# A change to a kernel

A Trainium2 kernel in raw Bass. Each change is traced through the code before it is run; then its result is given, and at the end why.

## The inputs

From the reference program:

~~~python
kernel_name = 'mk_gnn_resnorm_d4_gnn_r8_9682b7'
~~~

The reference program's inputs, by name, type and shape:

~~~text
x: float32 [12500, 128]
src: int32 [200000]
dst: int32 [200000]
L0_gnn_Wl1: float32 [128, 128]
L0_gnn_bl1: float32 [128]
L0_gnn_Wr1: float32 [128, 128]
L0_gnn_br1: float32 [128]
L0_gnn_att1: float32 [128]
L0_gnn_bias1: float32 [128]
L0_gnn_Wl2: float32 [128, 128]
L0_gnn_bl2: float32 [128]
L0_gnn_Wr2: float32 [128, 128]
L0_gnn_br2: float32 [128]
L0_gnn_att2: float32 [128]
L0_gnn_bias2: float32 [128]
L1_gnn_w_weight: float32 [128, 128]
L1_gnn_w_bias: float32 [128]
L1_gnn_a_weight: float32 [256]
L1_gnn_a_bias: float32 [1]
L1_gnn_trans_weight: float32 [128, 256]
L1_gnn_trans_bias: float32 [128]
L1_gnn_ln_gamma: float32 [128]
L1_gnn_ln_beta: float32 [128]
L2_gnn_W1: float32 [1, 256]
L2_gnn_b1: float32 [1]
L2_gnn_W2: float32 [128, 128]
L2_gnn_b2: float32 [128]
L2_gnn_w_ih: float32 [384, 128]
L2_gnn_w_hh: float32 [384, 128]
L2_gnn_b_ih: float32 [384]
L2_gnn_b_hh: float32 [384]
L3_gnn_W_src: float32 [128, 128]
L3_gnn_W_dst: float32 [128, 128]
L3_gnn_attn: float32 [8, 16]
L3_gnn_W_out: float32 [128, 128]
L3_gnn_b_out: float32 [128]
L3_gnn_gamma: float32 [128]
L3_gnn_beta: float32 [128]
~~~

## The kernel

This version passes the check below. Parts that the changes do not touch are left out, as marked.

~~~python
from contextlib import ExitStack
import concourse.bass as bass
from concourse import mybir
F32 = mybir.dt.float32
BF16 = mybir.dt.bfloat16
I32 = mybir.dt.int32
ALU = mybir.AluOpType
ACT = mybir.ActivationFunctionType
AX = mybir.AxisListType
P = 128
NEG = -1.0e30
SLOPE = 0.2
LN_EPS = 1e-5
G = 16
U = 4
# ... lines 16 to 21 stand in the diff
NBB = 7
HALVES = ((0, 4), (4, NBB))
def view(ap, free):
    return bass.AP(ap.tensor, ap.offset, [tuple(ap.ap[0])] + [tuple(f) for f in free])
class Turn:
    def __init__(self, n, j=None, per=U):
        self.n, self.j, self.per = n, j, per
    def runs(self, lag, of):
        return self.j is not None or 0 <= self.n - lag < of
    def slot(self, lag=0, slots=U):
        return (self.n - lag) % slots
    def number(self):
        return self.n if self.j is None else self.j * self.per + self.n
class Signal:
    def __init__(self, sem, each, base):
        self.sem, self.each, self.base = sem, each, base
    def at(self, it, k=0, lag=0):
        if isinstance(it, int):
            it = Turn(it)
        value = self.base + self.each * (it.n - lag) + k + 1
        if it.j is None:
            return (self.sem, value) if it.n >= lag else None
        return self.sem, it.j * (self.each * it.per) + value
class Landing:
    def __init__(self, sems, dmas, base):
        self.sems, self.gain, self.base = sems, 16 * dmas, base
    def sem(self, it, lag=0):
        n = it if isinstance(it, int) else it.n
        return self.sems[(n - lag) % len(self.sems)]
    def at(self, it, lag=0):
        if isinstance(it, int):
            it = Turn(it)
        value = self.base + self.gain * ((it.n - lag) // len(self.sems) + 1)
        if it.j is None:
            return (self.sem(it, lag), value) if it.n >= lag else None
        return self.sem(it, lag), it.j * (self.gain * it.per // len(self.sems)) + value
class Counts:
    def __init__(self, new):
        self.new, self.sems, self.spent = new, {}, {}
    def sem(self, name):
        if name not in self.sems:
            self.sems[name], self.spent[name] = self.new(name), 0
        return self.sems[name]
    def events(self, name, each, n):
        sem = self.sem(name)
        base = self.spent[name]
        self.spent[name] += each * n
        return Signal(sem, each, base)
    def landing(self, name, slots, dmas, n):
        assert n % slots == 0
        sems = [self.sem(f"{name}{k}") for k in range(slots)]
        base = self.spent[f"{name}0"]
        for k in range(slots):
            self.spent[f"{name}{k}"] += 16 * dmas * (n // slots)
        return Landing(sems, dmas, base)
class Chain:
    def __init__(self, sem):
        self.sem, self.n = sem, 0
    def did(self, ins):
        ins.then_inc(self.sem, 1)
        self.n += 1
        return self.so_far()
    def so_far(self):
        return (self.sem, self.n) if self.n else None
class On:
    def __init__(self, eng, anchor):
        self.eng, self.anchor = eng, anchor
    def wait_ge(self, point):
        if point is not None:
            self.eng.wait_ge(*point)
    def hold_ge(self, point):
        if point is not None:
            self.eng.wait_ge(*point)
            if not isinstance(point[1], int):
                self.eng.sem_inc(self.anchor, 1)
def long_turns(eng, n, depth, turn, per):
    assert (n - PEEL) % per == 0 and per % U == 0
    for i in range(PEEL):
        turn(Turn(i))
    with eng.Fori(0, (n - PEEL) // per) as j:
        for u in range(per):
            turn(Turn(PEEL + u, j, per))
    for i in range(n, n + depth):
        turn(Turn(i))
def turns(eng, n, depth, turn, ahead=0):
    assert ahead <= U
    end = n - U if ahead else n
    for i in range(PEEL):
        turn(Turn(i))
    with eng.Fori(PEEL // U, end // U) as j:
        for u in range(U):
            turn(Turn(u, j))
    for i in range(end, n + depth):
        turn(Turn(i))
def build(nc, a, out):
    N = a["x"].shape[0]
    T = a["src"].shape[0]
    NB = -(-N // P)
    T_REAL = a["t_real"]
    SC = -(-(T_REAL + NB) // P)
    S = SC * P
    NG = S // G
    assert T == S and NG % U == 0 and NB % NBB == 0
    GC = P // G
    NBT = NB // NBB
    def dram(name, shape, dt=F32):
        return nc.dram_tensor(name, shape, dt).ap()
    ET = 5 * G
    edge_tab = dram("edge_tab", (NG, P, ET))
    onehot_tab = dram("onehot_tab", (3, S * P), BF16)
    source_tab = dram("source_tab", (4, S * P), BF16)
    step_tab = dram("step_tab", (S, 3 * P + 2))
    col_tab = dram("col_tab", (3 * SC, P))
    RC = 2 * G
    R1, R8 = RC + 2 * G + 1, RC + 8 * (3 * G + 1)
    row_tab1 = dram("row_tab1", (NG, R1))
    row_tab8 = dram("row_tab8", (NG, R8))
    gather_a = dram("gather_a", (NB * P, P))
    gather_b = dram("gather_b", (NB * P, P))
    gather_c = dram("gather_c", (NB * P, P))
    scatter_s = [dram(f"scatter_s{k}", (NB * P + P, XW)) for k in range(NSUM)]
    gather_s2 = dram("gather_s2", (NB * P, P + 1))
    res = [dram(f"residual{n}", (NB * P, P)) for n in range(2)]
    with ExitStack() as ctx:
        counts = Counts(lambda name: ctx.enter_context(nc.semaphore(name)))
        anchor = counts.sem("wait_anchor")
        def sb(name, shape, dt=F32):
            return ctx.enter_context(nc.sbuf_tensor(name, shape, dt))
        bank = [ctx.enter_context(nc.psum_tensor(f"bank{n}", [P, 512], F32)) for n in range(8)]
        zeros = sb("zeros", [P, 6 * XW])
        ident = sb("ident", [P, P])
        iota = sb("iota", [P, P])
# ... lines 154 to 159 stand in the diff
        rows = sb("rows", [P, U, G, XW])
        lrelu = sb("lrelu", [P, 2, CH * P])
        oh_t = sb("oh_t", [P, 2, CH * P])
        oh_e = sb("oh_e", [P, 8, P])
        xw = sb("xw", [P, 2, CH * AW])
        edge_sb = sb("edge_sb", [P, U, ET])
        oh_ws = sb("oh_ws", [6, 2 * P], BF16)
        dump_row = sb("dump_row", [P, 1])
        oh_rows = sb("oh_rows", [5, U, G * P], BF16)
        step_sb = sb("step_sb", [P, U, 3 * P + 2])
        row_sb = sb("row_sb", [1, U, R8])
        param = sb("param", [P, 12 * P])
        att = sb("att", [P, P])
        logit = sb("logit", [P, P])
        masked = sb("masked", [P, 2, P])
        seg_fwd = sb("seg_fwd", [P, P])
        seg_max = sb("seg_max", [P, P])
        run_max = sb("run_max", [P, P])
        shifted = sb("shifted", [P, P])
        weight = sb("weight", [P, 2, P])
        minus_w = sb("minus_w", [P, 2, G])
        rescale = sb("rescale", [P, 2, P])
        decay_m = sb("decay_m", [P, P])
        carry = sb("carry", [1, 8 * (G + 1)])
        carry_in = sb("carry_in", [1, 8 * (G + 1)])
        cin_row = sb("cin_row", [1, P])
        cin = sb("cin", [P, 5])
        later = sb("later", [1, P])
        later_row = sb("later_row", [1, P])
        acc_tmp = sb("acc_tmp", [P, 2, AW])
        stats = sb("stats", [P, NBB, 6])
        moments = sb("moments", [P, NBB, 2])
        rstd = sb("rstd", [P, 2, NBB])
        norm_in = sb("norm_in", [P, 2, 2 * NBB])
        norm_by = sb("norm_by", [P, 2, 2 * NBB])
        recip = sb("recip", [P, 8 * NBB])
        col3 = sb("col3", [P, 3 * SC])
        tcoli = sb("tcoli", [P, SC], I32)
        hT_own = sb("hT", [P, 2 * CH * P])
        big1 = agg[:, :, :].rearrange("p a b -> p (a b)")
        big2 = dst_side[:, :, :].rearrange("p a b -> p (a b)")
        pool_rows = rows[:, :, :, :].rearrange("p a b c -> p (a b c)")
        agg_flat, dst_flat = big1, big2
        dst_parts = big2[:, 1:].bitcast(BF16).rearrange("p (n k) -> p n k", k=2)
        node_tile = lambda n: pool_rows[:, n * NBB * P:(n + 1) * NBB * P]
        tile3 = lambda n: node_tile(n).rearrange("p (b f) -> p b f", b=NBB)
        flat3 = lambda x: x[:, :, :].rearrange("p a b -> p (a b)")
        oh_node = lambda c: oh_t[:, c, :] if c < 2 else hT_own[:, (c - 2) * CH * P:(c - 1) * CH * P]
        hT = [hT_own, flat3(oh_t)[:, 0:NBB * P]]
        wcol = lambda n, k=1: param[:, n * P:(n + k) * P]
        bias3 = lambda n: view(wcol(n), [(0, NBB), (1, P)])
        nodes = lambda t: agg[:, t * NBB:(t + 1) * NBB, 0:P]
        def row_bcast(x, off=0, n=P):
            return bass.AP(x.tensor, x.offset + off, [(0, P), (1, n)])
        def one_col(x, off=0):
            return bass.AP(x.tensor, x.offset + off, [(1, P), (1, 1)])
        def one_value(x):
            return bass.AP(x.tensor, 0, [(0, P), (1, 1)])
        def blocks(ap2d, t):
            return ap2d[t * NBB * P:(t + 1) * NBB * P, :].rearrange("(b p) f -> p b f", p=P)
        consts_in = counts.sem("constants_in")
        first_in = counts.sem("first_nodes_in")
        prep_dve = Chain(counts.sem("prep_vector"))
        key_spread = counts.events("key_spread", 1, SC)
        key_spread_pe = counts.events("key_in_rows", 1, SC)
        key_copied = counts.events("key_copied", 1, SC)
        first_tiles = counts.events("tile_numbers", 1, 1)
        dst_in = [counts.landing("tile_dst_in", 2, 1, 2), counts.landing("later_dst_in", 1, SC - 2, 1)]
        dst_of = lambda c: dst_in[0].at(c) if c < 2 else dst_in[1].at(0)
        cols_made = counts.events("columns_made", 1, 1)
        src_in = counts.landing("tile_src_in", 2, 1, SC + SC % 2)
        step_made = counts.events("step_rows_made", 1, SC)
        onehot_made = counts.events("onehot_rows_made", 1, SC)
        source_made = counts.events("source_rows_made", 1, SC)
        step_saved = counts.landing("step_rows_saved", 2, 1, SC + SC % 2)
        onehot_saved = counts.landing("onehot_rows_saved", 2, 1, SC + SC % 2)
        source_saved = counts.landing("source_rows_saved", 2, 1, SC + SC % 2)
        tile_turned = counts.events("tile_turned", 1, SC)
        edges_made = counts.events("edge_columns_made", 1, SC)
        edge_saved = counts.sem("edge_table_saved")
# ... lines 240 to 437 left out
            own.did(e.tensor_copy(row8[:, 0:RC], row1[:, 0:RC]))
            own.did(e.tensor_copy(view(row8[:, RC:], [(G + 1, 8), (1, G + 1)]), view(row1[:, RC:], [(0, 8), (1, G + 1)])))
            e.tensor_copy(view(row8[:, RC + 8 * (G + 1):], [(G, 8), (1, G)]), view(row1[:, RC + G + 1:], [(0, 8), (1, G)])
                          ).then_inc(row_made.sem, 1)
        def dve_prep_tile(e, c):
            w, own, t = On(e, anchor), prep_dve, tile_set(c)
            w.wait_ge(own.so_far())
            w.wait_ge(dst_of(c))
            own.did(e.tensor_copy(t["d"], dst_all[:, c * P:(c + 1) * P]))
            w.wait_ge(src_in.at(c))
            own.did(e.tensor_copy(t["s"], t["si"]))
            w.wait_ge(own.so_far())
            own.did(e.tensor_scalar(t["rel"], t["d"], b128[:, c:c + 1], float(P), ALU.subtract, ALU.min))
            w.wait_ge(own.so_far())
            own.did(e.tensor_scalar(t["rel"], t["rel"], -1.0, None, ALU.max))
            w.wait_ge(step_saved.at(c, lag=2))
            own.did(e.memset(t["st"][:, 0:P + 1], NEG))
            w.wait_ge(own.so_far())
            own.did(e.tensor_tensor(t["st"][:, 1:P], t["d"][:, 1:P], t["d"][:, 0:P - 1], ALU.not_equal))
            own.did(e.tensor_scalar(t["st"][:, P + 1:2 * P + 1], t["d"], t["d"][:, 0:1], NEG, ALU.not_equal, ALU.mult))
            own.did(e.tensor_copy(t["st"][:, 2 * P + 1:2 * P + 2], t["rel"][:, 0:1]))
            own.did(e.tensor_scalar(t["st"][:, 2 * P + 2:3 * P + 2], t["d"], t["d"][:, P - 1:P], NEG, ALU.not_equal, ALU.mult))
            w.wait_ge(own.so_far())
            e.tensor_scalar(t["st"][:, 1:P], t["st"][:, 1:P], NEG, None, ALU.mult).then_inc(step_made.sem, 1)
            own.did(e.tensor_tensor(t["sq"], t["rel"], t["rel"], ALU.mult))
            w.wait_ge(own.so_far())
            own.did(e.tensor_copy(t["sqi"], t["sq"]))
            w.wait_ge(own.so_far())
            own.did(e.tensor_single_scalar(t["sqi"], t["sqi"], 255, ALU.bitwise_and))
            w.wait_ge(own.so_far())
            own.did(e.tensor_copy(t["lo"], t["sqi"]))
            w.wait_ge(onehot_saved.at(c, lag=2))
            own.did(e.tensor_copy(t["hl"][:, 2 * P:3 * P], t["rel"]))
            w.wait_ge(own.so_far())
            own.did(e.tensor_tensor(t["hl"][:, 0:P], t["sq"], t["lo"], ALU.subtract))
            w.wait_ge(own.so_far())
            e.tensor_copy(t["hl"][:, P:2 * P], t["lo"]).then_inc(onehot_made.sem, 1)
            own.did(e.tensor_single_scalar(t["qi"], t["si"], 7, ALU.arith_shift_right))
            w.wait_ge(own.so_far())
            own.did(e.tensor_copy(t["q"], t["qi"]))
            w.wait_ge(own.so_far())
            own.did(e.scalar_tensor_tensor(t["r"], t["q"], -float(P), t["s"], ALU.mult, ALU.add))
            w.wait_ge(own.so_far())
            own.did(e.tensor_tensor(t["rr"], t["r"], t["r"], ALU.mult))
            w.wait_ge(own.so_far())
            own.did(e.tensor_copy(t["rri"], t["rr"]))
            w.wait_ge(own.so_far())
            own.did(e.tensor_single_scalar(t["rri"], t["rri"], 255, ALU.bitwise_and))
            w.wait_ge(own.so_far())
            own.did(e.tensor_copy(t["rlo"], t["rri"]))
            w.wait_ge(source_saved.at(c, lag=2))
            own.did(e.tensor_copy(t["sl"][:, 2 * P:3 * P], t["r"]))
            own.did(e.tensor_scalar(t["sl"][:, 3 * P:4 * P], t["q"], float(P), None, ALU.mult))
            w.wait_ge(own.so_far())
            own.did(e.tensor_tensor(t["sl"][:, 0:P], t["rr"], t["rlo"], ALU.subtract))
            w.wait_ge(own.so_far())
            e.tensor_copy(t["sl"][:, P:2 * P], t["rlo"]).then_inc(source_made.sem, 1)
            es = edge_stage[:, c * GC:(c + 1) * GC, :]
            part = lambda n: es[:, :, n * G:(n + 1) * G]
            ps = lambda n: bank[c % 2][:, n * P:(n + 1) * P].rearrange("p (g k) -> p g k", k=G)
            mt = mtmp.rearrange("p (g k) -> p g k", k=G)
            w.wait_ge(tile_turned.at(c))
            own.did(e.tensor_copy(part(0).bitcast(I32), ps(1)))
            own.did(e.tensor_copy(part(1), ps(0)))
            own.did(e.tensor_scalar(part(2), ps(0), 0.0, NEG, ALU.is_lt, ALU.mult))
            own.did(e.tensor_scalar(mt, ps(0), P - 0.5, NEG, ALU.is_gt, ALU.mult))
            own.did(e.tensor_copy(part(3), ps(1)))
            own.did(e.tensor_copy(part(4), ps(2)))
            w.wait_ge(own.so_far())
            e.tensor_tensor(part(2), part(2), mt, ALU.add).then_inc(edges_made.sem, 1)
        class Edges:
            def __init__(self, src_rows, heads, vector, saved):
                self.src_rows, self.heads, self.vector, self.saved = src_rows, heads, vector, saved
                self.RW, self.hw, self.aw = heads * G, P // heads, AW if heads > 1 else XW
                self.width = P if vector else P + 1
                self.FC0 = RC + heads * (G + 1)
                self.FL0 = RC + heads * (2 * G + 1)
                self.SW = 3 * P + 2 if heads > 1 else 2 * P + 2
                self.rw = R8 if heads > 1 else R1
                self.row_tab = row_tab8 if heads > 1 else row_tab1
# ... lines 518 to 528 stand in the diff
                    self.sloped, self.larger, self.scored, self.summed = four("sloped"), four("larger"), four("times_att"), four("logits")
                else:
                    self.split, self.added = counts.events("scores_in_parts", 5, 1), one("parts_added")
                    self.score, self.leaky = one("scores"), one("scores_sloped")
                if self.wide:
                    self.scaled, self.scaled_ones, self.half = four("scaled_rows"), four("scaled_ones"), one("old_sums_scaled")
                    self.later = one("maxima_of_later_steps")
                    self.later_row, self.run_first = one("later_maxima_row"), one("maxima_up_to_step")
                self.onehot_e = four("onehot_by_edge") if self.wide else each("weighted_onehot")
                self.block, self.acc = four("block_sums"), each("sums_added")
                self.to_steps, self.lasts, self.carried = one("logits_to_steps"), one("lasts_to_row"), one("carry_to_steps")
                self.to_edges, self.to_nodes = one("maxima_to_edges"), one("factors_to_nodes")
                self.decay, self.exps, self.minus = one("decay"), one("weights"), one("minus_weights")
                self.rescaled, self.fwd, self.back = one("rescale"), one("maxima_forward"), one("maxima_back")
                self.kept, self.row, self.carry, self.cin_row = one("carry_kept"), one("row_copied"), one("carry_made"), one("carry_row")
                self.cin, self.run, self.drop, self.shifted = one("carry_in"), one("running_maxima"), one("drop"), one("shifted")
                self.less, self.factors = one("decay_less_one"), one("decay_by_node")
                self.masked = one("masked")
                self.zeroing, self.zeroed = [], None
            def w_last(self, it, lag, c):
                return self.onehot_e.at(it, c if self.wide else c * CH + CH - 1, lag)
        def sum_bank(g):
            return bank[(1, 4, 5)[g // 2 % 3]]
        def same_bank_last(g):
            return 2 * [p for p in range(G // 2) if sum_bank(2 * p) is sum_bank(g)][-1] + 1
        def offsets(e, engine, it, lag, at, unit):
            _, v = nc.values_load_multi_w_load_instructions(
                row_sb[0:1, it.slot(lag), at:at + G].bitcast(I32), engines=[engine], min_val=0, max_val=(NB - 1) * unit,
                skip_runtime_bounds_check_because="the blocks are clamped to NB - 1 where the table is made")
            return v
        def sp_edges(e, L):
            w = On(e, anchor)
            def turn(it):
                u, i = it.slot(), it.number()
                w.hold_ge(L.acc.at(it, G - 1, lag=U))
                w.hold_ge(L.tab.at(it, lag=U))
                e.dma_start(edge_sb[:, u, :], edge_tab[bass.ds(i, 1), :, :].rearrange("o p k -> (o p) k")).then_inc(L.tab.sem(it), 16)
                e.dma_start(oh_rows[0:3, u, :], onehot_tab[:, bass.ds(i * (G * P), G * P)]).then_inc(L.tab.sem(it), 16)
                e.dma_start(row_sb[0:1, u, 0:L.rw], L.row_tab[bass.ds(i, 1), :]).then_inc(L.tab.sem(it), 16)
                for hd in range(L.heads):
                    e.dma_start(step_sb[hd * G:(hd + 1) * G, u, 0:L.SW], step_tab[bass.ds(i * G, G), 0:L.SW]).then_inc(L.tab.sem(it), 16)
                if it.j is None:
                    for table, z0, z1 in L.zeroing[it.n::PEEL]:
                        e.dma_start(table[z0 * P:z1 * P, :].rearrange("(p b) f -> p (b f)", p=P), zeros[:, 0:(z1 - z0) * XW]
                                    ).then_inc(L.zeroed, 16)
            turns(e, NG, 0, turn)
        def pool_edges(e, L):
            w = On(e, anchor)
            w.wait_ge(L.opened.at(0))
            def turn(it):
                u = it.slot()
# ... lines 580 to 588 stand in the diff
            turns(e, NG, 0, turn)
        def pe_edges(e, L):
            w = On(e, anchor)
            w.wait_ge(L.opened.at(0))
            RW = L.RW
            lt, st, rt_ = bank[6][0:RW, 0:P], bank[6][:, P:P + RW], bank[6][:, P:P + RW]
            y1, y2 = bank[6][0:1, 2 * P:2 * P + RW], bank[6][0:RW, 3 * P:3 * P + 1]
            y0, y3 = bank[6][0:1, 0:RW], bank[6][0:RW, 3 * P + 1:3 * P + 2]
            def distances(it, c, lag):
                if c == 0:
                    w.hold_ge(L.tab.at(it, lag=lag))
                w.wait_ge(L.onehot_t.at(it, c - 1, lag) if c else L.onehot_t.at(it, NCH - 1, lag + 1))
                e.matmul(bank[0][:, :], oh_w[:, :], oh_rows[:, it.slot(lag), c * CH * P:(c + 1) * CH * P],
                         start=True, stop=True).then_inc(L.dist.sem, 1)
            def side(it, c, at):
                w.wait_ge(L.onehot_t.at(it, c))
                if L.vector:
                    w.wait_ge(L.gat[c].at(it))
                    w.wait_ge(L.larger.at(it, c - 2) if c >= 2 else L.larger.at(it, c + 2, lag=1))
                elif c == 0:
                    w.wait_ge(L.split.at(0, 4))
                    w.wait_ge(L.added.at(it, lag=2))
                for k in range(CH):
                    g = c * CH + k
                    oh = oh_node(c)[:, k * P:(k + 1) * P] if L.vector else oh_node(c).bitcast(BF16)[:, k * P:(k + 1) * P]
                    if L.vector:
                        o = bank[2 + c % 2][:, k * P:(k + 1) * P]
                        e.matmul(o, oh, dst_flat[:, bass.ds(at[g], P)], start=True, stop=False)
                        e.matmul(o, ident[:, :], rows[:, it.slot(), g, 0:P], start=False, stop=True).then_inc(L.side.sem, 1)
                    else:
                        o = bank[2 + it.slot(0, 2)][:, 4 * g:4 * g + 4].rearrange("p (a b) -> p a b", b=2)
                        e.matmul(o, oh, dst_parts[:, bass.ds(at[g], 2), :], start=True, stop=True).then_inc(L.side.sem, 1)
            def block_sums(it, g):
                if L.wide:
                    if g % CH == 0:
                        w.wait_ge(L.onehot_e.at(it, g // CH, lag=2))
                        w.wait_ge(L.scaled.at(it, g // CH, lag=2))
                        w.wait_ge(L.scaled_ones.at(it, g // CH, lag=2))
                else:
                    w.wait_ge(L.onehot_e.at(it, g, lag=2))
                if g % 2 == 0:
                    w.wait_ge(L.acc.at(it, g - 5, lag=2) if g >= 6 else L.acc.at(it, same_bank_last(g), lag=3))
                r = (xw[:, (g // CH) % 2, (g % CH) * AW:(g % CH) * AW + AW] if L.wide else rows[:, it.slot(2), g, 0:XW])
                ins = e.matmul(sum_bank(g)[:, (g % 2) * AW:(g % 2) * AW + L.aw], oh_e[:, g % 8, :], r,
                               start=True, stop=True)
                if g % CH == CH - 1:
                    ins.then_inc(L.block.sem, 1)
            def edge_distances(it, c, lag):
                w.wait_ge(L.w_last(it, lag, c - 1) if c else L.w_last(it, lag + 1, NCH - 1))
                for k in range(CH):
                    g = c * CH + k
                    ins = e.matmul(bank[7][:, k * P:(k + 1) * P], oh_rows[:, it.slot(lag), g * P:(g + 1) * P], oh_w[:, :],
                                   start=True, stop=True)
                ins.then_inc(L.edist.sem, 1)
            def turn(it):
                now, one, two = it.runs(0, NG), it.runs(1, NG), it.runs(2, NG)
                if now:
                    w.hold_ge(L.tab.at(it))
                    at = offsets(e, mybir.EngineType.PE, it, 0, G, P)
                    if not L.vector:
                        distances(it, 0, 0)
                for c in range(NCH):
                    if not L.vector and now and c + 1 < NCH:
                        distances(it, c + 1, 0)
                    if now:
                        side(it, c, at)
                    if L.vector and c < 2 and now:
                        distances(it, c + 2, 0)
                    if L.vector and c >= 2 and it.runs(-1, NG):
                        distances(it, c - 2, -1)
                    if two:
                        for g in range(c * CH, (c + 1) * CH):
                            block_sums(it, g)
                    if one and c == 0:
                        w.hold_ge(L.masked.at(it, lag=1))
                        if L.wide:
                            w.hold_ge(L.later.at(it, lag=2))
                        e.transpose(lt, masked[:, it.slot(1, 2), 0:RW], ident[:, :]).then_inc(L.to_steps.sem, 1)
                    if one and c == 1:
                        w.hold_ge(L.back.at(it, lag=1))
# ... lines 669 to 671 left out
                    if one and c == 2:
                        w.hold_ge(L.cin_row.at(it, lag=1))
                        ins = e.transpose(y2, cin_row[:, 0:RW], ident[0:1, 0:1])
                        if L.wide:
                            w.hold_ge(L.later_row.at(it, lag=1))
                            ins = e.transpose(y3, later_row[:, 0:RW], ident[0:1, 0:1])
                        ins.then_inc(L.carried.sem, 1)
                    if one and c == 3:
                        w.hold_ge(L.run.at(it, lag=1))
                        e.transpose(rt_, run_max[0:RW, :], ident[0:RW, 0:RW]).then_inc(L.to_edges.sem, 1)
                    if two and c == 0:
                        w.hold_ge(L.factors.at(it, lag=2))
# ... lines 684 to 693 left out
        def act_edges(e, L):
# ... lines 695 to 697 left out
            def onehot_by_node(it, c, lag):
                w.wait_ge(L.dist.at(it, c, lag))
                w.wait_ge(L.side.at(it, c * CH + CH - 1, lag + 1))
# ... lines 701 to 723 left out
            def turn(it):
# ... lines 725 to 738 left out
                for c in range(NCH):
# ... lines 740 to 745 left out
                    if now and L.vector:
                        w.wait_ge(L.side.at(it, c * CH + CH - 1))
# ... lines 748 to 760 left out
        def dve_edges(e, L):
# ... lines 762 to 840 left out
            def turn(it):
# ... lines 842 to 847 left out
                if two:
                    w.hold_ge(L.tab.at(it, lag=2))
# ... lines 850 to 964 left out
                if now:
# ... lines 966 to 968 left out
                    else:
                        w.wait_ge(L.side.at(it, G - 1))
                        for c in range(NCH):
                            w.wait_ge(L.gat[c].at(it))
# ... lines 973 to 984 left out
        class Sources:
            def __init__(self, free, saved):
# ... lines 987 to 995 left out
                four = lambda name: counts.events(name, NCH, NG)
# ... lines 997 to 1000 left out
                self.other, self.dist, self.sdist = four("side_sums"), four("distances"), four("edge_distances")
                self.found, self.again = four("scores_by_block"), four("sources_again")
                self.onehot_t, self.onehot_s = four("onehot_by_node"), four("onehot_by_edge")
# ... lines 1004 to 1019 left out
        def sp_sources(e, S_):
            w = On(e, anchor)
            w.wait_ge(S_.open.at(0, U - 1))
            def turn(it):
                u, i = it.slot(), it.number()
                w.hold_ge(S_.block.at(it, G - 1, lag=U))
                w.hold_ge(S_.same_made.at(it, G - 1, lag=U))
                w.hold_ge(S_.aim_f.at(it, lag=U))
                w.hold_ge(S_.tab.at(it, lag=U))
# ... lines 1029 to 1033 left out
        def pool_sources(e, S_):
# ... lines 1035 to 1038 left out
            def turn(it):
                if not it.runs(1, NG):
                    return
                for g in range(G):
                    k = g % NSUM
                    if g % 2 == 0:
                        w.hold_ge(S_.ready.at(it, g // 2, lag=1))
                    w.hold_ge(S_.scattered(it, k, g // NSUM - G // NSUM))
# ... lines 1047 to 1049 left out
        def pe_sources(e, S_):
# ... lines 1051 to 1054 left out
            def turn(it):
                now, one = it.runs(0, NG), it.runs(1, NG)
                u, v = it.slot(), it.slot(1)
                if now:
                    w.hold_ge(S_.tab.at(it))
                    at = offsets(e, mybir.EngineType.PE, it, 0, 0, AW)
                for c in range(NCH):
# ... lines 1062 to 1079 left out
                    if now:
# ... lines 1081 to 1088 left out
                        for h in (2 * c, 2 * c + 1):
                            w.hold_ge(S_.onehot_t.at(it, c))
                            w.hold_ge(S_.kept.at(it, h - 2) if h >= 2 else S_.kept.at(it, h + 6, lag=1))
# ... lines 1092 to 1198 left out
        class Dense:
            def __init__(self, params, loads, stores, norms, halves, ready, counted, weights=0):
                n = NBT
                self.ready = ready
                used = counted.split()
                def sig(field, name, each, times):
                    return counts.events(name, each, times) if field in used else None
                self.params = counts.landing("parameters_in", 1, params, 1)
                self.x_in = counts.landing("nodes_in", 2, loads, n) if loads else None
                self.out_saved = counts.landing("table_saved", 2, 1, n) if "out_saved" in used else None
# ... lines 1209 to 1222 left out
                self.mixed = sig("mixed", "mixed", 2 if "mixed_out" in used else 1, n)
# ... lines 1224 to 1237 left out
                self.used = sig("used", "nodes_used", 1, n)
# ... lines 1239 to 1298 left out
        def both_sides(e, w, D, t, stage3, b_src, b_dst):
            w.wait_ge(D.out_saved.at(t, lag=2))
            for q in range(4):
# ... lines 1302 to 1305 left out
                side = dst_side[:, t * NBB + 2 * q:t * NBB + 2 * q + n, :]
                if b_src is None:
                    e.tensor_copy(o, src[:, :, 0, :])
                    e.tensor_copy(side, src[:, :, 1, :]).then_inc(D.product_out.sem, 1)
                else:
                    e.tensor_tensor(o, src[:, :, 0, :], view(wcol(b_src), [(0, n), (1, P)]), ALU.add)
                    e.tensor_tensor(side, src[:, :, 1, :], view(wcol(b_dst), [(0, n), (1, P)]), ALU.add).then_inc(D.product_out.sem, 1)
# ... lines 1313 to 1418 left out
        def sp_dense2(e, D):
# ... lines 1420 to 1431 left out
            for t in range(NBT):
                w.wait_ge(D.used.at(t, lag=3))
# ... lines 1434 to 1495 left out
        def dve_dense2(e, D):
# ... lines 1497 to 1508 left out
            for r in range(NBT + 3):
                if r < NBT:
                    w.wait_ge(D.entered.at(r))
                    w.wait_ge(D.kept.at(r))
                    e.tensor_tensor(nodes(r), nodes(r), node2(r), ALU.add).then_inc(D.used.sem, 1)
                    w.wait_ge(D.used.at(r))
# ... lines 1515 to 1671 left out
        def dve_dense3(e, D):
# ... lines 1673 to 1697 left out
            for r, means, first, second, products in rounds3():
# ... lines 1699 to 1707 left out
                if second:
# ... lines 1709 to 1713 left out
                    e.tensor_tensor(a3, a3, nodes(t), ALU.add).then_inc(D.used.sem, 1)
                    w.wait_ge(D.used.at(t))
# ... lines 1716 to 1729 left out
        def sp_dense4(e, D):
# ... lines 1731 to 1745 left out
            def load(t):
                w.wait_ge(D.used.at(t, lag=3))
# ... lines 1748 to 1812 left out
        def act_dense4(e, D):
# ... lines 1814 to 1832 left out
            def curve(t, k):
                w.wait_ge(D.gate.at(t, k))
                if k == 0:
                    w.wait_ge(D.used.at(t, lag=1))
# ... lines 1837 to 1875 left out
        def dve_dense4(e, D):
# ... lines 1877 to 1921 left out
            for r in range(NBT + 1):
                if r:
                    w.wait_ge(D.used.at(r - 1))
# ... lines 1925 to 1938 left out
                if r < NBT:
# ... lines 1940 to 1944 left out
                    e.tensor_tensor(nodes(r), tmp3, node_x(r), ALU.add).then_inc(D.used.sem, 1)
# ... lines 1946 to 1953 left out
        def sp_dense5(e, D):
# ... lines 1955 to 1964 left out
            def load(t):
                w.wait_ge(D.used.at(t, lag=3))
# ... lines 1967 to 2034 left out
        def dve_dense5(e, D):
# ... lines 2036 to 2061 left out
            for r in range(1, NBT + 2):
# ... lines 2063 to 2068 left out
                if r >= 2:
# ... lines 2070 to 2074 left out
                    e.tensor_tensor(nodes(t), nodes(t), node5(t), ALU.add).then_inc(D.used.sem, 1)
                    w.wait_ge(D.used.at(t))
# ... lines 2077 to 2085 left out
        D2 = Dense(6, 2, 0, 1, 1, [E1.acc.at(NG - 1, G - 1)],
                   "weights_turned weights_made zeroed entered turned turned_kept started divided kept shift normed used score score_out", weights=2)
# ... lines 2088 to 2090 left out
        D3 = Dense(10, NSUM, 1, 2, 2, [S1.block.at(NG - 1, G - 1), S1.same_made.at(NG - 1, G - 1)]
                   + [(sem, 16 * (G // NSUM) * NG) for sem in S1.into],
                   "out_saved weights_turned weights_kept weights_made entered turned turned_kept turned2 turned2_kept mixed mixed_out kept shift normed1 normed "
                   "used score score_out pair total", weights=3)
        D3.free = D2.score_out.at(NBT - 1)
        E2 = Edges(gather_s2, 1, False, D3.saved())
        D4 = Dense(11, 1, 1, 1, 2, [E2.acc.at(NG - 1, G - 1)],
                   "out_saved weights_turned weights_kept weights_made started entered turned turned_kept turned2 turned2_kept product product_out "
                   "side_out gate gate_out rz kept shift first first_done third_done normed used", weights=6)
        D4.free = D3.saved() + [D3.score_out.at(NBT - 1)]
        E3 = Edges(gather_c, 8, True, D4.saved())
        D5 = Dense(4, 1, 2, 2, 1, [E3.acc.at(NG - 1, G - 1)], "weights_made entered turned turned_kept mixed first kept shift normed1 normed used")
# ... lines 2103 to 2202 left out
~~~

## The check

Each version is built for the chip and then run in the instruction-level simulator with its race detector on. The run must end, and the outputs must be finite and agree with the reference within bounds. A version can fail by a data race, a semaphore race, a deadlock, NaN or inf, wrong values, a read of memory that it has not written, or a refusal by the build. The simulator fills memory that was never written with NaN and refuses most reads of bytes that still belong to an earlier tile.

## Change 1, to the kernel above

~~~diff
--- before.py
+++ after.py
@@ -16,6 +16,7 @@
 PEEL = 2 * U
 CH = 4
 NCH = G // CH
+LEAD = 10
 AW = 136
 XW = 130
 NSUM = 4
@@ -154,6 +155,7 @@
         ones = sb("ones", [P, P])
         oh_w = sb("oh_w", [5, P], BF16)
         minus_half = sb("minus_half", [P, NBB])
+        pause = sb("pause", [P, 8])
         agg = sb("agg", [P, NB, AW])
         dst_side = sb("dst_side", [P, max(NB, 64), P])
         dst_score = sb("dst_score", [P, NB])
@@ -518,11 +520,11 @@
                 one = lambda name: counts.events(name, 1, NG)
                 four = lambda name: counts.events(name, NCH, NG)
                 each = lambda name: counts.events(name, G, NG)
-                self.behind = 2 if vector else 1
                 self.opened, self.cleared = counts.events("rows_and_carry_set", 1, 1), counts.events("sums_cleared", 1, 1)
                 self.tab = counts.landing("tables_in_slot", U, 3 + heads, NG)
                 self.gat = [counts.landing(f"rows_in_chunk{c}_slot", U, CH, NG) for c in range(NCH)]
                 self.dist, self.side, self.edist = four("distances"), each("side_sums"), four("edge_distances")
+                self.paused = four("pause_filled")
                 self.onehot_t = four("onehot_by_node")
                 self.wide = heads > 1
                 if vector:
@@ -580,9 +582,10 @@
                 w.hold_ge(L.tab.at(it))
                 for c in range(NCH):
                     w.hold_ge(L.block.at(it, c, lag=U))
-                    used = (c - L.behind) * CH + CH - 1
-                    w.hold_ge(L.side.at(it, used) if c >= L.behind else L.side.at(it, used + G, lag=1))
+                    e.memset(pause[:, :], 0.0).then_inc(L.paused.sem, 1)
+                    w.hold_ge(L.paused.at(it, c))
                     for g in range(c * CH, (c + 1) * CH):
+                        w.hold_ge(L.side.at(it, g - LEAD) if g >= LEAD else L.side.at(it, g + G - LEAD, lag=1))
                         e.indirect_dma_start(rows[:, u, g, 0:L.width], None, L.src_rows,
                                              bass.IndirectOffsetOnAxis(ap=edge_sb[:, u, g:g + 1].bitcast(I32), axis=0)
                                              ).then_inc(L.gat[c].sem(it), 16)
~~~

### Trace

1. The diff, in order.
   - `LEAD = 10` is a new constant.
   - `pause` is new SBUF, [128, 8] F32, 32 bytes a partition.
   - `self.behind` goes.
   - `self.paused = four("pause_filled")` adds one semaphore, 4 events a turn.
   - In `pool_edges`, one `side` wait per chunk is removed. In its place come a memset of `pause` with an increment, a wait on that increment, and one `side` wait per gather.

2. Space and legality of `pause`. With NB = 98, the large tensors are `agg` 53312, `dst_side` 50176, `rows` 33280 and `oh_rows` 16384 bytes. All the listed tensors come to about 211 KB plus 16·SC. The Trainium skill's SBUF page gives about 208 KiB usable. SC is not printed, but the growth is only 32 bytes. The Pool engine may memset SBUF, and no printed line reads `pause`.

3. Does the memset race with the previous one? `e.memset(pause[:, :], 0.0).then_inc(L.paused.sem, 1)` is followed by `w.hold_ge(L.paused.at(it, c))`.
   - Turn 0 waits for base+1..4 and turn 1 for base+5..8.
   - Turn 8 is j = 2, u = 0: 2·(4·4)+c+1 = 33+c, and 32 memsets came before. This matches.
   - The last turn, NG-1, c = 3, needs 4·NG, which equals the total.
   
   Each memset is waited for before the next one is issued. Only Pool increments this semaphore, so one increment meets each wait. E1, E2 and E3 take successive bases through `spent`.

4. The new `side` values. For g = 0..9 the wait is `side.at(it, g + 6, lag=1)`, the previous turn's 6..15. For g = 10..15 it is this turn's 0..5. At turn 0 the lagged form returns None because `it.n >= lag` fails. At turn 8 (j = 2, n = 0), g = 0 gives 128-16+7 = 119, which is turn 7's event 6, since 7·16+7 = 119. At NG-1, g = 15 asks for that turn's event 5, which exists.

5. Can this form a cycle? In vector mode PE runs `w.wait_ge(L.gat[c].at(it))` before `side`. g = 10 needs side 0, hence gathers 0..3. g = 14 needs side 4, hence gathers 4..7. All of these are issued earlier.
   - Old vector waits were 11 and 15 of the previous turn, then 3 and 7 of this one. The new ones are at most 9, 13, this turn's 1, and 5.
   - Old scalar waits were 15 of the previous turn, then 3, 7 and 11. The new ones are weaker there too.
   
   Every new threshold is implied by the one it replaces, and the memset depends only on Pool. No cycle is added.

6. Did the removed wait protect `rows`? The slot is `u`, reused after U = 4 turns. `w.hold_ge(L.block.at(it, c, lag=U))` stays before the gathers of chunk c. In E2 `block_sums` reads `rows[:, it.slot(2), g, 0:XW]` on PE, and the block count follows that read. In E3 PE waits for `scaled` and `scaled_ones` before its block products; the lines producing them are left out. The direct PE read of `rows` in `side` precedes the same turn's block products, which run two turns later. PE matmuls complete in program order by the skill's TensorE page. The printed slot protection does not rest on the removed wait.

7. Can different gathers meet one `gat` wait? `gat[c]` has a semaphore per slot with gain 16·4 = 64. Turn 0 waits for 64 and turn 4 for 128. Turn 4's gathers follow block(0, c), which follows PE's vector wait, or in E2 DVE's `gat` wait before the scores that feed the weighted one-hots. Only the full count is used, as the skill's DMA page demands.

8. More gathers now fly. In vector mode g = 13 needs side 3, so chunk 0 has landed and gathers 4..13 may be open: ten, where eight were possible before. The destinations are distinct `g` columns. The hangs page warns about descriptors on the Pool queue. Ten gathers of 128 rows are about 1280 pairs, small against the 16 KiB per partition carveout over the ring partitions. In E2 `side` has no wait on `gat` of its own, so its landed count was bounded by that wait only loosely before too.

9. Are the gather offsets safe? SP rewrites `edge_sb` slot u only after `L.acc.at(it, G - 1, lag=U)`, beyond the gathers' landing. Pool still waits for `L.tab.at(it)`.

10. Remaining builder matters: one more semaphore, with a total that cannot be formed, and `behind`, whose only printed uses are replaced. More `anchor` increments meet no wait in the printed lines.

11. The riskiest access is the earlier write of `rows[:, u, g]`. It is closed by `L.block.at(it, c, lag=U)`. No printed line leads to a race, cycle or wrong value, so the forecast is a pass.

Verdict before the run: it passes the check (chance of passing: 86 in 100).

### Result

The version passed the check. It also gave the right result on a Trainium2 chip.

## Why change 1 passed

A near version failed with a semaphore race:

~~~text
SemaphoreRace: Pool (I-1788) waits for semaphore $150 rows_in_chunk0_slot0 >= 16, which can be met by Pool (I-1782) (incremented it to 16) and also by Pool (I-1785) (incremented it to 32): on hardware the wait may pass after either.
~~~

From that version to this one:

~~~diff
--- before.py
+++ after.py
@@ -17,4 +17,5 @@
 CH = 4
 NCH = G // CH
+LEAD = 10
 AW = 136
 XW = 130
@@ -155,4 +156,5 @@
         oh_w = sb("oh_w", [5, P], BF16)
         minus_half = sb("minus_half", [P, NBB])
+        pause = sb("pause", [P, 8])
         agg = sb("agg", [P, NB, AW])
         dst_side = sb("dst_side", [P, max(NB, 64), P])
@@ -519,9 +521,9 @@
                 four = lambda name: counts.events(name, NCH, NG)
                 each = lambda name: counts.events(name, G, NG)
-                self.behind = 2 if vector else 1
                 self.opened, self.cleared = counts.events("rows_and_carry_set", 1, 1), counts.events("sums_cleared", 1, 1)
                 self.tab = counts.landing("tables_in_slot", U, 3 + heads, NG)
                 self.gat = [counts.landing(f"rows_in_chunk{c}_slot", U, CH, NG) for c in range(NCH)]
                 self.dist, self.side, self.edist = four("distances"), each("side_sums"), four("edge_distances")
+                self.paused = four("pause_filled")
                 self.onehot_t = four("onehot_by_node")
                 self.wide = heads > 1
@@ -576,7 +578,4 @@
             w = On(e, anchor)
             w.wait_ge(L.opened.at(0))
-            def landed(it, g, lag=0):
-                point = L.gat[g // CH].at(it, lag)
-                return point and (point[0], point[1] - 16 * (CH - 1 - g % CH))
             def turn(it):
                 u = it.slot()
@@ -584,8 +583,8 @@
                 for c in range(NCH):
                     w.hold_ge(L.block.at(it, c, lag=U))
-                    used = (c - L.behind) * CH + CH - 1
-                    w.hold_ge(L.side.at(it, used) if c >= L.behind else L.side.at(it, used + G, lag=1))
+                    e.memset(pause[:, :], 0.0).then_inc(L.paused.sem, 1)
+                    w.hold_ge(L.paused.at(it, c))
                     for g in range(c * CH, (c + 1) * CH):
-                        w.hold_ge(landed(it, g - 2) if g >= 2 else landed(it, g + G - 2, lag=1))
+                        w.hold_ge(L.side.at(it, g - LEAD) if g >= LEAD else L.side.at(it, g + G - LEAD, lag=1))
                         e.indirect_dma_start(rows[:, u, g, 0:L.width], None, L.src_rows,
                                              bass.IndirectOffsetOnAxis(ap=edge_sb[:, u, g:g + 1].bitcast(I32), axis=0)
~~~

The easiest place to break is the throttle on the gathers. All `CH` = 4 gathers of a chunk increment one semaphore, `L.gat[c].sem(it)`, by 16 each. The near version's `landed` waited inside that count: before gather g = 2 of turn 0 the code calls `landed(it, 0)`, which asks for 64 - 16·3 = 16. The message says I-1782 or I-1785 can meet that wait. The skill's DMA page gives the rule: with two DMAs in flight on one semaphore, an intermediate value does not tell which bytes have landed.

This version throttles with `w.hold_ge(L.side.at(it, g - LEAD) ...)`. Those counts come from PE matmuls, one increment per `g` (in vector mode on the second of its two matmuls), and the TensorE page says matmuls complete in program order. In the printed lines `L.gat` is now waited for only at `.at`, the full 64 per turn of a slot.

`L.paused` has one Pool memset per increment, and each is waited for before the next memset, so only one increment can meet each wait.

The new `side` thresholds are no higher than the removed chunk waits, so no cycle is added. They do not protect `rows` either: `w.hold_ge(L.block.at(it, c, lag=U))` guards slot reuse and stays in place. For E3 that rests partly on left-out lines for `scaled`.

The trace in hindsight. The forecast was right. Steps 4 to 7 decided it: side values no higher than the removed ones, `rows` reuse held by `block`, and only full counts taken on `gat`. The recount agrees: 33+c, 119, 64 and 128, the old waits 11, 15, 3, 7, and ten open gathers against eight.

Steps 6 and 7 leaned on left-out lines for `scaled` and the scores. Those readings stay unshown, but the pass and the right result on the chip settle for this program the doubts about the semaphore total, leftover uses of `behind`, and descriptor room for ten gathers.

To carry over. When a throttle on DMAs is changed, check whether several DMAs in flight share the semaphore with no wait between them: wait on it at a count that takes in every one of those that may be in flight by then, give each its own semaphore, or take the threshold from a counter whose increments complete in order. Then check separately which wait guards slot reuse.
